# A change to a kernel

A Trainium2 kernel in raw Bass. Each change is traced through the code before it is run; then its result is given, and at the end why.

## The inputs

The reference program's inputs, by name, type and shape:

~~~text
x: float32 [4, 512, 256]
ctx_1024: float32 [4, 512, 256]
L0_ffn_rms_w: float32 [256]
L0_ffn_gate_w: float32 [8, 256]
L0_ffn_W1: float32 [8, 256, 1024]
L0_ffn_b1: float32 [8, 1024]
L0_ffn_W2: float32 [8, 1024, 256]
L0_ffn_b2: float32 [8, 256]
L1_xattn_Wq: float32 [256, 256]
L1_xattn_bq: float32 [256]
L1_xattn_Wk: float32 [256, 256]
L1_xattn_bk: float32 [256]
L1_xattn_Wv: float32 [256, 256]
L1_xattn_bv: float32 [256]
L1_xattn_Wo: float32 [256, 256]
L1_xattn_bo: float32 [256]
L1_ffn_gate_w: float32 [256, 8]
L1_ffn_w1: float32 [8, 256, 1024]
L1_ffn_w2: float32 [8, 1024, 256]
~~~

## The kernel

This version passes the check below. Parts that the changes do not touch are left out, as marked.

~~~python
from contextlib import ExitStack
import concourse.bass as bass
from concourse import mybir
ALU = mybir.AluOpType
ACT = mybir.ActivationFunctionType
AX = mybir.AxisListType
F32 = mybir.dt.float32
F32R = mybir.dt.float32r
BF16 = mybir.dt.bfloat16
I32 = mybir.dt.int32
U32 = mybir.dt.uint32
P = 128
B, T, D = 4, 512, 256
H, HD = 16, 16
E, F = 8, 1024
NT = B * T // P
TB = T // P
DC = D // P
FC = F // P
HG = 4
NG = H // HG
SLOTS = B * NG
STEPS = SLOTS * TB
VW = 32
PAIR = 2
HALF_P = P // 2
QK_ROWS = 3 * HD
# ... lines 28 to 30 left out
SEL_TILES = B * T // P + E - 1
CAP = 2 * T // E
# ... lines 33 to 38 left out
        self.eng, self.sem, self.n = eng, sem, 0
    def link(self, ins):
        self.n += 1
        ins.then_inc(self.sem, 1)
        self.eng.wait_ge(self.sem, self.n)
# ... lines 44 to 50 left out
def first_root(dve, chain, y, x, tmp, scale, eps):
# ... lines 52 to 54 left out
    return dve.tensor_scalar(y.bitcast(I32), u.bitcast(I32), -1.0, RSQRT_MAGIC, ALU.mult, ALU.add)
def rsqrt(dve, chain, y, x, tmp, scale, eps):
    v, u = tmp
    chain.link(first_root(dve, chain, y, x, tmp, scale, eps))
    for _ in range(3):
        chain.link(dve.tensor_tensor(u, y, y, ALU.mult))
        chain.link(dve.scalar_tensor_tensor(u, u, -0.5, v, ALU.mult, ALU.mult))
        chain.link(dve.scalar_tensor_tensor(y, u, 1.5, y, ALU.add, ALU.mult))
# ... lines 63 to 69 stand in the diff
        ins = dve.bn_stats(ln.stats[:, i], m.x[:, i])
    chain.link(ins)
    for i in tiles:
# ... lines 73 to 86 stand in the diff
    for c in range(DC):
        for j in range(TB):
            ins = pe.transpose(to[:, c, j * P:(j + 1) * P], m.ln.xn[b][:, j, c * P:(c + 1) * P], m.ident[:])
    ins.then_inc(m.xt_full, 1)
def keep_turned(dve, m, layer, b, of):
    dve.wait_ge(m.xt_full, b + 1)
    if b == 3:
        dve.wait_ge(m.logits_full, 1)
    to = m.xnt[b % 3]
    if layer == 0:
        dve.wait_ge(m.ln_consts_in, 32)
        ins = dve.tensor_tensor(to, of, m.rms_t[:].unsqueeze(2).to_broadcast([P, DC, T]), ALU.mult)
    else:
        ins = dve.tensor_copy(to, of)
    ins.then_inc(m.xt_copied, 1)
def gate_products(pe, m, b, to, tiles=range(TB)):
    pe.wait_ge(m.xt_copied, b + 1)
    for n, j in enumerate(tiles):
        for c in range(DC):
            ins = pe.matmul(to[:, n * E:(n + 1) * E], m.xnt[b % 3][:, c, j * P:(j + 1) * P], m.gate[:, c], start=(c == 0), stop=(c == DC - 1))
    return ins
def store_normalised(eng, m, dram, b):
    eng.wait_ge(m.xl_ready, b + 1)
    eng.dma_start(dram["xl"][T * b:T * (b + 1)].rearrange("(j p) d -> p j d", p=P), m.ln.xn[b][:]).then_inc(m.xl_stored, 16)
EARLY_AT = ({(60, 1): ("x", 0), (61, 1): ("x", 1), (62, 1): ("x", 2)}, {(40, 1): ("x", 0), (50, 1): ("x", 1)})
GROUPS = 2
GB = B // GROUPS
ROWS = 2 * GB * E
# ... lines 115 to 121 stand in the diff
    chain.link(dve.max_index(s.best_at[:, cols], s.best[:, cols], s.rows[:, r % 2]))
    if r < ROUNDS - 1:
        chain.link(dve.match_replace(s.rows[:, (r + 1) % 2], s.best[:, cols], s.rows[:, r % 2], -1.0))
def weights_for_rows(dve, chain, s):
    chain.link(dve.tensor_reduce(s.top, s.prob, AX.X, ALU.add))
    chain.link(dve.reciprocal(s.top, s.top))
    for h in range(2):
        ins = dve.tensor_tensor(s.prob_j[:, :, h].rearrange("p j b e -> p b j e"), s.prob.rearrange("p (b h j) e -> p h b j e", b=GB, h=2)[:, h],
                                s.top.rearrange("p (b h j) -> p h b j", b=GB, h=2)[:, h].unsqueeze(3).to_broadcast([P, GB, 2, E]), ALU.mult)
    return ins
# ... lines 132 to 138 left out
def attention_schedule(layer):
# ... lines 140 to 164 left out
    if layer == 1:
        for b in range(B):
            last = 16 * b + 19
            put(("at", b, 0), last + 1)
            put(("at", b, 1), last + 1)
            put(("a", b, 0), last + 3, 0)
# ... lines 171 to 177 stand in the diff
    steps = range(-AHEAD, STEPS + 12)
    index = {}
    for job in first + [job for t in steps for pos in range(2) for job, n in pieces.get((t, pos), []) if n == 0]:
        index[job] = len(index)
    for jobs in ended.values():
        jobs.sort(key=lambda job: index[job])
    return first, pieces, ended, steps, index, q_at
# ... lines 185 to 187 left out
        for half in range(2):
# ... lines 189 to 196 left out
def attention(nc, m, layer, dram):
    first, pieces, ended, steps, index, q_at = attention_schedule(layer)
# ... lines 199 to 201 left out
    M_ROWS = QK_ROWS + n_bias
    S_ROWS = M_ROWS + MAX_ROWS
    NV = 2 if layer == 0 else B
    with ExitStack() as ctx:
        def sb(name, shape, dt):
            return ctx.enter_context(nc.sbuf_tensor(f"a{layer}_{name}", shape, dt))
        def sem(name):
            return m.ctx.enter_context(nc.semaphore(f"a{layer}_{name}"))
# ... lines 210 to 213 left out
        probs = sb("probs", [P, 3, HG, T], F32) if layer == 0 else m.probs
# ... lines 215 to 217 left out
        xn = sb("xn", [P, 2, 2, D], F32)
# ... lines 219 to 223 left out
        stats = sb("stats", [P, NT, 6], F32)
        mv = sb("mv", [P, NT, 2], F32)
        rstd = sb("rstd", [P, NT], F32)
        neg_mean = sb("neg_mean", [P, NT], F32)
        tmp = [sb(f"tmp{i}", [P, NT], F32) for i in range(2)]
# ... lines 229 to 239 left out
        else:
# ... lines 241 to 243 left out
            xnt = sb("xnt", [P, 2, DC, 2 * P], F32)
# ... lines 245 to 259 left out
        ln = m.ln = Memory()
        ln.stats, ln.mv, ln.rstd, ln.tmp = stats, mv, rstd, tmp
# ... lines 262 to 265 left out
        m.xl_ready = sem("xl_ready")
        m.xt_full = sem("xt_full")
        m.xt_copied = sem("xt_copied")
        m.logits_full = sem("logits_full")
        m.xl_stored = sem("xl_stored")
# ... lines 271 to 280 left out
        else:
            v_full = sem("v_full")
            m.max_off = sem("max_off")
            m.exp_done = sem("exp_done_sel")
            m.picks_ready = sem("picks_ready")
            m.sel_in = sem("sel_in")
            bo_full = sem("bo_full")
            root_begun = sem("root_begun")
# ... lines 289 to 294 stand in the diff
        q_ready = sem("q_ready")
        q_first = sem("q_first")
        q_stored = [sem(f"q_stored{i}") for i in range(2)]
        loaded = [sem(f"loaded{i}") for i in range(2)]
# ... lines 299 to 302 left out
        misc_free = sem("misc_free")
# ... lines 304 to 307 left out
        st_full = sem("st_full")
        exp_done = sem("exp_done")
        v_ready = sem("v_ready")
        pv_done = sem("pv_done")
# ... lines 312 to 377 left out
        with nc.Block() as block:
            @block.sync
            def _(sp):
# ... lines 381 to 391 left out
                def rows_in_place(dst, scr, b, part, par):
                    g0, g1 = groups(b, part)
                    rows = slice(par * HALF_P, par * HALF_P + QK_ROWS)
                    cols = slice((par * HG * PAIR + PAIR * g0) * T, (par * HG * PAIR + PAIR * g1) * T)
# ... lines 396 to 427 left out
                def load_max(s):
# ... lines 429 to 432 left out
                    for par in range(2):
                        rows = slice(par * HALF_P + M_ROWS, par * HALF_P + S_ROWS)
# ... lines 435 to 490 left out
            def _(pool):
# ... lines 492 to 513 left out
                def values(b):
                    if b >= 2:
                        pool.wait_ge(pv_done, 16 * (b - 1))
# ... lines 517 to 529 left out
                for t in steps:
# ... lines 531 to 539 left out
                    for pos in range(2):
                        for job in ended.get((t, pos), []):
                            if job[0] == "q":
                                queries(job[1])
                            if job[0] == "o" and layer == 0 and job[1] < SLOTS - 1:
                                s = job[1]
                                b, g = s // NG, s % NG
                                pool.wait_ge(misc_free, index[job] + 1)
                                xs = x[:, TB * b:TB * (b + 1), g * HG * HD:(g + 1) * HG * HD]
                                pool.tensor_tensor(xs, xs, att[:, s % 2], ALU.add).then_inc(att_added, 1)
                    if layer == 1:
                        for b in range(B):
                            if t == max(16 * b - 12, -2):
# ... lines 553 to 555 left out
                                pool.tensor_tensor(xs, xs, bo[:].unsqueeze(1).to_broadcast([P, TB, D]), ALU.add).then_inc(att_added, 1)
                if layer == 1:
                    for b in range(GB):
                        cols = slice(TB * b, TB * (b + 1))
                        pool.wait_ge(root_begun, b + 1)
                        y, v, u = rstd[:, cols], tmp[0][:, cols], tmp[1][:, cols]
                        for _ in range(3):
                            chain.link(pool.tensor_tensor(u, y, y, ALU.mult))
                            chain.link(pool.tensor_tensor(u, u, v, ALU.mult))
                            chain.link(pool.tensor_scalar(u, u, -0.5, 1.5, ALU.mult, ALU.add))
# ... lines 566 to 571 stand in the diff
                    s = job[1]
                    pe.wait_ge(neg_ready, s + 1)
                    for qt in range(TB):
                        ins = pe.transpose(misc[0:2 * MAX_ROWS, qt * P:(qt + 1) * P],
                                           neg_max[:, s % 2, qt].rearrange("p a c h -> p (a c h)").bitcast(F32), m.ident[:])
# ... lines 577 to 591 left out
                def job_q1(job, o):
                    i = job[1]
                    if o == 0:
                        pe.wait_ge(misc_free, index["qt", i] + 1)
# ... lines 596 to 611 left out
                def keep_awake(n):
                    for _ in range(n):
                        pe.matmul((ring[:, 0] if layer else m.ps_out)[:, 0:P], m.ident[:], m.ident[:], start=True, stop=True)
                def job_at(job, n):
                    _, b, c = job
                    pe.wait_ge(misc_free, index["o", NG * b + NG - 1] + 1)
# ... lines 618 to 660 left out
                def maxima_scores(n):
# ... lines 662 to 676 left out
                    for par in range(2):
                        rows = slice(par * HALF_P, par * HALF_P + M_ROWS)
                        ins = pe.matmul(to[:, par], qa[rows, b % 2, g, p, qt * P:(qt + 1) * P], ka[rows, b % 2, g, p], start=True, stop=True)
                    ins.then_inc(mx_full, 1)
                def scores(n):
# ... lines 682 to 689 left out
                    for par in range(2):
                        rows = slice(par * HALF_P, par * HALF_P + S_ROWS)
                        ins = pe.matmul(to[:, par], ka[rows, b % 2, g, p, kc * P:(kc + 1) * P], qa[rows, b % 2, g, p], start=True, stop=True)
                    ins.then_inc(st_full, 1)
                def weigh(t, half):
# ... lines 695 to 698 left out
                    cols = slice(half * T // 2, (half + 1) * T // 2)
# ... lines 700 to 712 left out
                def early(t, half):
                    if (t, half) in EARLY_AT[layer]:
                        kind, n = EARLY_AT[layer][t, half]
# ... lines 716 to 749 left out
            def _(act):
# ... lines 751 to 778 left out
                def normed(i, j):
# ... lines 780 to 787 left out
                    nc.scalar.activation(to, of, ACT.Identity, bias=neg_mean[:, k:k + 1], scale=rstd[:, k:k + 1]).then_inc(xn_ready, 1)
# ... lines 789 to 812 left out
                for t in steps:
# ... lines 814 to 817 left out
                    for half in range(2):
                        n = 2 * t + half
                        if 0 <= t < STEPS:
                            act.wait_ge(st_full, n + 1)
                            if t >= 3:
                                act.wait_ge(pv_done, t - 2)
                            nc.scalar.activation(probs[:, t % 3, 2 * half:2 * half + 2], unit("s", n), ACT.Exp, scale=HD ** -0.5).then_inc(exp_done, 1)
                        if half == 1 and t >= TB and t % TB == 0 and t // TB <= SLOTS:
                            s = t // TB - 1
                            if s >= 2:
                                act.wait_ge(misc_full, index["o", s - 2] + 1)
                            act.wait_ge(pv_done, TB * (s + 1))
# ... lines 830 to 832 left out
                        if layer == 1 and (t, half) in TILES_AT:
                            b, j = TILES_AT[t, half]
                            i = TB * b + j
                            if j == 0:
                                act.wait_ge(root_ready, b + 1)
# ... lines 838 to 844 stand in the diff
                        if layer == 1 and (t, half) == (54, 0):
                            act.wait_ge(m.max_off, 1)
                            nc.scalar.activation(sel.prob, sel.work, ACT.Exp).then_inc(m.exp_done, 1)
            @block.vector
            def _(dve):
# ... lines 850 to 856 left out
                def tile_stats(b0, b1):
                    tiles = range(TB * b0, TB * b1)
                    cols = slice(TB * b0, TB * b1)
# ... lines 860 to 868 left out
                    dve.scalar_tensor_tensor(neg_mean[:, cols], mv[:, cols, 0], -1.0, rstd[:, cols], ALU.mult, ALU.mult).then_inc(stats_done, 1)
                def dve_job(job):
                    if job[0] not in ("o", "a", "g", "r", "p", "w"):
                        return
                    dve.wait_ge(misc_full, index[job] + 1)
                    if job[0] == "g":
                        dve.wait_ge(q_ready, 2 * B)
                        dve.tensor_copy(m.logits[:, 2 * job[1]:2 * job[1] + 2], misc[:, 0:2 * E].rearrange("p (n e) -> p n e", e=E)).then_inc(misc_free, 1)
                        if job[1] < 3:
                            return
                        dve.wait_ge(misc_free, index[job] + 1)
                        lg = m.logits[:, 0:GB * TB]
                        chain.link(dve.tensor_reduce(sel.top, lg, AX.X, ALU.max))
                        dve.tensor_tensor(sel.work, lg, sel.top.unsqueeze(2).to_broadcast([P, GB * TB, E]), ALU.subtract).then_inc(m.max_off, 1)
                        return
                    if job[0] == "r":
                        dve.tensor_copy(sel.rows[:, 0], misc[0:ROWS, 0:T // 2]).then_inc(misc_free, 1)
                        dve.wait_ge(misc_free, index[job] + 1)
                        return
                    if job[0] == "p":
                        dve.tensor_copy(sel.picks, misc[:, 0:2 * ROWS].rearrange("p (w h n) -> p w h n", w=2, h=2)).then_inc(misc_free, 1)
                        return
                    if job[0] == "w":
                        other = [misc[:, what * GB * E:(what + 1) * GB * E] for what in range(2)]
                        better_half(dve, chain, m, sel, 0, other).then_inc(misc_free, 1)
# ... lines 894 to 919 left out
                def maxima(n):
# ... lines 921 to 926 left out
                    if w == 7:
# ... lines 928 to 932 left out
                        dve.scalar_tensor_tensor(neg_max[:, s % 2, :, :, 1], src, -1.0, neg_max[:, s % 2, :, :, 0].bitcast(F32),
                                                 ALU.mult, ALU.subtract).then_inc(neg_ready, 1)
# ... lines 935 to 941 left out
                else:
                    added(1)
                    tile_stats(1, 2)
                    for i in range(2):
                        dve.wait_ge(misc_free, index["q", i] + 1)
# ... lines 947 to 955 left out
                for t in steps:
                    for half in range(2):
# ... lines 958 to 965 left out
                        if layer == 1 and (t, half) in STATS_AT:
                            b, n = STATS_AT[t, half]
                            if n == 0:
                                dve.wait_ge(misc_free, index["a", b, 1] + 1)
# ... lines 970 to 973 left out
                            elif n == 2:
                                for i in range(TB * b, TB * (b + 1)):
                                    ins = dve.bn_aggr(mv[:, i], stats[:, i])
                                chain.link(ins)
                            else:
                                cols = slice(TB * b, TB * (b + 1))
                                first_root(dve, chain, rstd[:, cols], mv[:, cols, 1], [z[:, cols] for z in tmp], *NORM[1]).then_inc(root_begun, 1)
                        if layer == 1 and (t, half) == (55, 0):
                            dve.wait_ge(m.exp_done, 1)
                            weights_for_rows(dve, chain, sel).then_inc(m.picks_ready, 1)
# ... lines 984 to 992 stand in the diff
    if layer == 1:
        m.between.close()
def moe_top1(nc, m, dram):
# ... lines 996 to 1001 stand in the diff
    m.ctx_t = kept("ctx_t", [P, B, DC, T], F32)
    m.wq, m.wv, m.wo = (kept(f"w{c}", [P, DC, D], F32) for c in "qvo")
    m.bqk = kept("bqk", [P, 2, DC], F32)
    m.bv_t = kept("bv_t", [P, DC], F32)
    m.bo = kept("bo", [P, D], F32)
    with ExitStack() as ctx:
        def sb(name, shape, dt):
            return ctx.enter_context(nc.sbuf_tensor(f"e0_{name}", shape, dt))
        def sem(name):
            return m.ctx.enter_context(nc.semaphore(f"e0_{name}"))
        x = m.x
        ln = m.ln = Memory()
        ln.xn = {3: sb("xn", [P, TB, D], F32)[:]}
# ... lines 1015 to 1018 left out
        before = sb("before", [P, E, E], F32)
# ... lines 1020 to 1024 left out
        stats = sb("stats", [P, NT, 6], F32)
        mv = sb("mv", [P, NT, 2], F32)
        rstd = sb("rstd", [P, NT], F32)
        tmp = [sb(f"tmp{i}", [P, NT], F32) for i in range(2)]
        ln.stats, ln.mv, ln.rstd, ln.tmp = stats, mv, rstd, tmp
        logits = m.logits
        prob = sb("prob", [P, NT, E], F32)
        work = sb("work", [P, NT, E], F32)
        top = sb("top", [P, NT], F32)
# ... lines 1034 to 1042 left out
        which = sb("which", [P, SEL_TILES, E], F32)
# ... lines 1044 to 1053 left out
        token = sb("token", [P, SEL_TILES], F32)
# ... lines 1055 to 1067 left out
        max_off = sem("max_off")
        exp_done = sem("exp_done")
# ... lines 1070 to 1104 left out
        with nc.Block() as block:
# ... lines 1106 to 1127 left out
            def _(pool):
                def gather(n):
                    if n >= n_tiles:
                        return
                    if n >= 2:
                        pool.wait_ge(xst_full, n - 1)
                    pool.indirect_dma_start(xs[:, n % 2], None, dram["xl"], bass.IndirectOffsetOnAxis(from_row[:, n:n + 1], 0)).then_inc(xs_in[n % 2], 16)
# ... lines 1135 to 1143 left out
            def _(act):
# ... lines 1145 to 1179 left out
                def turn_of_loop(it, ks=range(2)):
                    for k in ks:
# ... lines 1182 to 1184 left out
                        for half in range(2):
                            act.wait_ge(h_full, 2 * n + half + 1)
                            for q in range(4):
                                fc = 4 * half + q
# ... lines 1189 to 1193 left out
            def _(pe):
                def keep_awake(n):
                    for _ in range(n):
                        pe.matmul(m.ps_st[:, 3, 0:P], m.ident[:], m.ident[:], start=True, stop=True)
# ... lines 1198 to 1256 left out
                def turn_of_loop(it, ks=range(2)):
                    for k in ks:
# ... lines 1259 to 1261 left out
                        for half in range(2):
                            wait_from(pe, hid_ready, 8 * n - 12 + 4 * half)
                            for q in range(4):
                                fc = 4 * half + q
# ... lines 1266 to 1283 left out
            def _(dve):
# ... lines 1285 to 1341 left out
                dve.tensor_tensor(xst[:, 0], turned, weight.to_broadcast([P, DC, P]), ALU.mult).then_inc(xst_ready, 1)
                def turn_of_loop(it, ks=range(2)):
                    for k in ks:
                        n = it * 2 + k
                        if not isinstance(n, int) or n + 1 < n_tiles:
                            dve.wait_ge(xst_full, n + 2)
                            dve.tensor_tensor(xst[:, 1 - k], turned, weight.to_broadcast([P, DC, P]), ALU.mult).then_inc(xst_ready, 1)
# ... lines 1349 to 1353 left out
def moe_top_k(nc, m, dram):
    with ExitStack() as ctx:
        def sb(name, shape, dt):
            return ctx.enter_context(nc.sbuf_tensor(f"e1_{name}", shape, dt))
        def sem(name):
            return m.ctx.enter_context(nc.semaphore(f"e1_{name}"))
        x = m.x
        N = GROUPS * E
        W = GB * CAP
        GT = GB * TB
        HALF = DC * F
        sums = sb("sums", [P, NT, D], F32)
        ln = m.ln = Memory()
        ln.xn = {b: sb(f"xn{b}", [P, TB, D], F32)[:] for b in range(GB, B)}
        zero = sb("zero", [P, D], F32)
        ln.stats = sb("stats", [P, NT, 6], F32)
        ln.mv = sb("mv", [P, NT, 2], F32)
        ln.rstd = sb("rstd", [P, NT], F32)
        ln.tmp = [sb(f"tmp{i}", [P, NT], F32) for i in range(2)]
        sel = Memory()
        sel.work = sb("work", [P, GT, E], F32)[:]
        sel.prob = sb("prob", [P, GT, E], F32)[:]
        sel.top = sb("top", [P, GT], F32)[:]
        sel.prob_j = sb("prob_j", [P, 2, 2, GB, E], F32)[:]
        sel.rows = sb("rows", [ROWS, 2, T // 2], F32)[:]
        sel.best = sb("best", [ROWS, CAP], F32)[:]
        sel.best_at = sb("best_at", [ROWS, CAP], U32)[:]
        sel.best_tok = sb("best_tok", [ROWS, CAP], F32)[:]
# ... lines 1382 to 1388 stand in the diff
        hf = sb("hf", [P, 4, W], F32)
        hr = sb("hr", [P, 2, FC, W], F32R)
        ys = sb("ys", [P, 2, GB, D], F32)
        half_b = sb("half_b", [P, 2, TB, D], BF16)
        zero_set = sem("zero_set")
# ... lines 1394 to 1402 stand in the diff
        h_copied = sem("h_copied")
        h_split = sem("h_split")
        y_full = sem("y_full")
# ... lines 1406 to 1410 left out
        out_stored = sem("out_stored")
        dve_chain = sem("dve_chain")
        y_bank = (m.ps_out, m.ps_misc)
# ... lines 1414 to 1420 stand in the diff
                def load_weights(i, part):
                    cols = slice(part * HALF, (part + 1) * HALF)
                    sp.dma_start(wf[:, cols], dram["w1"][i % E, :, cols]).then_inc(w_in[part], 16)
                def load_sum(b):
                    sp.dma_start(sums[:, TB * b:TB * (b + 1)], dram["acc"][b * T:(b + 1) * T].rearrange("(j p) d -> p j d", p=P)).then_inc(sum_in[b], 16)
                def store_out(b):
                    sp.wait_ge(out_ready, b + 1)
# ... lines 1428 to 1439 stand in the diff
                        for b in range(GB):
                            load_sum(b)
                    if i == E + 6:
# ... lines 1443 to 1453 left out
            def _(pool):
                def gather(i):
                    e, b0 = i % E, GB * (i // E)
                    if i == E:
                        pool.wait_ge(routed, 1)
                        pool.wait_ge(m.xl_stored, 16 * B)
                    for b in range(GB):
                        pool.indirect_dma_start(xg[:, i % 2, b], None, dram["xl"], bass.IndirectOffsetOnAxis(m.token[:, e, b0 + b:b0 + b + 1], 0)).then_inc(gathered[i % 2], 16)
                def scatter(i):
                    e, b0 = i % E, GB * (i // E)
                    if e:
                        pool.wait_ge(y_added[1 - i % 2], 16 * GB * ((i + 1) // 2))
                    for b in range(GB):
                        pool.wait_ge(y_copied, GB * i + b + 1)
                        done = y_added[i % 2] if i < N - 1 else last_added[b]
                        pool.indirect_dma_start(dram["acc"], bass.IndirectOffsetOnAxis(m.token[:, e, b0 + b:b0 + b + 1], 0), ys[:, i % 2, b], None,
                                                compute_op=ALU.add).then_inc(done, 16)
# ... lines 1471 to 1481 stand in the diff
                        pool.wait_ge(x_full, i + 1)
                        gather(i + 2)
                    if i:
                        scatter(i - 1)
                    if i + 1 < E:
                        second_low(i + 1)
                scatter(N - 1)
            @block.scalar
            def _(act):
                def weights_high(i):
                    for part in range(2):
                        act.wait_ge(w_in[part], 16 * (i + 1))
                        cols = slice(part * HALF, (part + 1) * HALF)
                        nc.scalar.copy(wr[i % 2][0][:, cols], wf[:, cols]).then_inc(w_hi[part], 1)
                for i in range(N):
                    for fc in range(FC):
                        act.wait_ge(h_full, FC * i + fc + 1)
                        bank = m.ps_st[:, fc % 4, 0:W]
                        nc.scalar.activation(hr[:, 0, fc], bank, ACT.Gelu_apprx_tanh)
# ... lines 1501 to 1521 stand in the diff
                    if i:
                        pe.wait_ge(x_split, i)
                    for c in range(DC):
# ... lines 1525 to 1531 stand in the diff
                    k = i % 2
                    pe.wait_ge(w_lo[0], i + 1)
                    pe.wait_ge(x_split, i + 1)
                    for fc in range(FC):
                        if FC * i + fc >= 4:
                            pe.wait_ge(h_copied, FC * i + fc - 3)
                        for c in range(DC):
                            for wp, xp in terms:
# ... lines 1540 to 1550 stand in the diff
                            pe.transpose(ps_sel[:, ROWS:2 * ROWS], sel.best_tok, m.ident[0:ROWS, 0:ROWS]).then_inc(picks_turned, 1)
                        if i == DONE_IN and fc == 6:
                            pe.wait_ge(m.picks_ready, 5)
# ... lines 1554 to 1569 stand in the diff
                            pe.wait_ge(y_copied, GB * (i - 1) + b + 1)
                        for fc in range(FC):
                            if b == 0:
                                pe.wait_ge(h_split, FC * i + fc + 1)
                            for hp, wp in terms:
# ... lines 1575 to 1580 stand in the diff
                def split_x(i):
                    dve.wait_ge(x_full, i + 1)
                    chain.link(dve.tensor_copy(xt[:, 0], ps_x))
                    dve.tensor_tensor(xt[:, 1], ps_x, xt[:, 0].bitcast(F32), ALU.subtract).then_inc(x_split, 1)
                def first_low(i):
                    dve.wait_ge(w_hi[0], i + 1)
                    dve.tensor_tensor(wr[i % 2][1][:, 0:HALF], wf[:, 0:HALF], wr[i % 2][0][:, 0:HALF].bitcast(F32), ALU.subtract).then_inc(w_lo[0], 1)
                def second_low(i):
                    dve.wait_ge(w_hi[1], i + 1)
                    dve.tensor_tensor(wr[i % 2][1][:, HALF:], wf[:, HALF:], wr[i % 2][0][:, HALF:].bitcast(F32), ALU.subtract).then_inc(w_lo[1], 1)
                def weighted(i, b):
                    if b == 0 and i >= 2:
# ... lines 1593 to 1622 stand in the diff
                        if i == DONE_IN and fc == 6:
                            dve.wait_ge(picks_turned, 3)
                            other = [ps_sel[:, T // 2 + what * GB * E:T // 2 + (what + 1) * GB * E] for what in range(2)]
                            better_half(dve, chain, m, sel, 1, other).then_inc(routed, 1)
# ... lines 1627 to 1644 stand in the diff
                        if ROUNDS_IN[i][1] == ROUNDS:
                            dve.tensor_scalar(sel.best_tok, sel.best_at, m.row_base[:, 1:2], None, ALU.add).then_inc(m.picks_ready, 1)
                    weighted(i, 1)
                    if E + 4 <= i < E + 4 + GB:
# ... lines 1649 to 1651 left out
def setup(nc, ctx, dram):
# ... lines 1653 to 1655 left out
    m.logits = ctx.enter_context(nc.sbuf_tensor("logits", [P, NT, E], F32))
    m.token = ctx.enter_context(nc.sbuf_tensor("token", [P, E, B], U32))
# ... lines 1658 to 1662 left out
    m.xnt = [ctx.enter_context(nc.sbuf_tensor(f"xnt{b}", [P, DC, T], F32))[:] for b in range(3)]
    m.x = ctx.enter_context(nc.sbuf_tensor("x_res", [P, NT, D], F32))
    m.ident = ctx.enter_context(nc.sbuf_tensor("ident", [P, P], F32))
# ... lines 1666 to 1668 left out
    m.ps_st = m.ps_ring[:, 2:6]
    m.ps_out = ctx.enter_context(nc.psum_tensor("ps_out", [P, 512], F32))
    m.ps_misc = ctx.enter_context(nc.psum_tensor("ps_misc", [P, 512], F32))
    m.ident_in = ctx.enter_context(nc.semaphore("ident_in"))
    for name, shape in (("q_scr", (B, 3, D, T)), ("k_scr", (B, 3, D, T)),
                        ("ys", (B * T + SEL_TILES * P, D)), ("xl", (B * T, D)), ("acc", (B * T, D))):
        dram[name] = nc.dram_tensor(f"scratch_{name}", shape, F32).ap()
# ... lines 1676 to 1716 left out
def laid_out(np, i):
# ... lines 1718 to 1727 left out
    b1 = np.asarray(i["L0_ffn_b1"]).reshape(E, FC, P).transpose(0, 2, 1)
# ... lines 1729 to 1741 left out
def kernel(**inputs):
# ... lines 1743 to 1747 left out
    arrays, dram = {}, {}
    for name, a in {**laid_out(np, inputs), **shape_constants(np)}.items():
        arrays[f"in_{name}"] = a
        dram[name] = nc.dram_tensor(f"in_{name}", a.shape, _mybir.dt.from_np(a.dtype), kind="ExternalInput").ap()
    dram["out"] = nc.dram_tensor("out_x", (B, T, D), F32, kind="ExternalOutput").ap()
    program(nc, dram)
    return run(nc, [arrays], core_ids=[0]).results[0]["out_x"]
~~~

## The check

Each version is built for the chip and then run in the instruction-level simulator with its race detector on. The run must end, and the outputs must be finite and agree with the reference within bounds. A version can fail by a data race, a semaphore race, a deadlock, NaN or inf, wrong values, a read of memory that it has not written, or a refusal by the build. The simulator fills memory that was never written with NaN and refuses most reads of bytes that still belong to an earlier tile.

## Change 1, to the kernel above

~~~diff
--- before.py
+++ after.py
@@ -63,7 +63,13 @@
 class Memory:
     pass
 NORM = ((1.0 + RMS_EPS, LN_EPS * RMS_EPS), (1.0, LN_EPS))
-def statistics(dve, chain, m, layer, b0, b1):
+def normal_tiles(dve, m, b0, b1):
+    ln = m.ln
+    for b in range(b0, b1):
+        for i in range(TB * b, TB * (b + 1)):
+            ins = dve.tensor_scalar(ln.xn[b][:, i % TB], m.x[:, i], ln.mv[:, i, 0:1], ln.rstd[:, i:i + 1], ALU.subtract, ALU.mult)
+        ins.then_inc(m.xl_ready, 1)
+def normalise(dve, chain, m, layer, b0, b1):
     ln = m.ln
     tiles, cols = range(TB * b0, TB * b1), slice(TB * b0, TB * b1)
     for i in tiles:
@@ -73,14 +79,6 @@
         ins = dve.bn_aggr(ln.mv[:, i], ln.stats[:, i])
     chain.link(ins)
     rsqrt(dve, chain, ln.rstd[:, cols], ln.mv[:, cols, 1], [z[:, cols] for z in ln.tmp], *NORM[layer])
-def normal_tiles(dve, m, b0, b1):
-    ln = m.ln
-    for b in range(b0, b1):
-        for i in range(TB * b, TB * (b + 1)):
-            ins = dve.tensor_scalar(ln.xn[b][:, i % TB], m.x[:, i], ln.mv[:, i, 0:1], ln.rstd[:, i:i + 1], ALU.subtract, ALU.mult)
-        ins.then_inc(m.xl_ready, 1)
-def normalise(dve, chain, m, layer, b0, b1):
-    statistics(dve, chain, m, layer, b0, b1)
     normal_tiles(dve, m, b0, b1)
 def turn_normalised(pe, m, b, to):
     pe.wait_ge(m.xl_ready, b + 1)
@@ -115,7 +113,7 @@
 ROUNDS = CAP // 8
 STATS_AT = {(26, 0): (0, 0), (26, 1): (0, 1), (27, 0): (0, 2), (27, 1): (0, 3), (42, 0): (1, 0), (42, 1): (1, 1), (43, 0): (1, 2), (43, 1): (1, 3)}
 TILES_AT = {(38, 0): (0, 0), (38, 1): (0, 1), (39, 0): (0, 2), (39, 1): (0, 3), (46, 0): (1, 0), (46, 1): (1, 1), (47, 0): (1, 2), (47, 1): (1, 3)}
-ROUNDS_AT = {57: (0, 1), 58: (1, 3), 59: (3, 5), 60: (5, 7), 61: (7, 9), 62: (9, 11), 63: (11, 13), 65: (13, 15), 69: (15, 16)}
+ROUNDS_AT = {57: (0, 1), 58: (1, 3), 59: (3, 5), 60: (5, 7), 61: (7, 9), 62: (9, 11), 63: (11, 13), 65: (13, 16)}
 def pick(dve, chain, s, r):
     cols = slice(8 * r, 8 * r + 8)
     chain.link(dve.max(s.best[:, cols], s.rows[:, r % 2]))
@@ -171,7 +169,7 @@
             put(("a", b, 1), last + 5, 0)
         for n, t in enumerate((45, 46, 51, 53)):
             put(("g", n), t, 0)
-        for kind, t in (("r", 57), ("p", 73), ("w", 74)):
+        for kind, t in (("r", 57), ("p", 68), ("w", 69)):
             put((kind, 0), t, 0)
     for jobs in pieces.values():
         jobs.sort(key=lambda job: -job[1])
@@ -289,6 +287,8 @@
             root_ready = sem("root_ready")
             m.w_in = [sem(f"w_in{i}") for i in range(2)]
             m.w_hi = [sem(f"w_hi{i}") for i in range(2)]
+            m.w_lo = [sem(f"w_lo{i}") for i in range(2)]
+            m.gathered = [sem(f"gathered{i}") for i in range(2)]
             bo_ready = sem("bo_ready")
         rows_in = [sem(f"rows_in{i}") for i in range(2)]
         vaug_set = sem("vaug_set")
@@ -566,6 +566,12 @@
                             chain.link(pool.tensor_tensor(y, y, u, ALU.mult))
                         chain.link(pool.tensor_tensor(tmp[0][:, cols], mv[:, cols, 0], rstd[:, cols], ALU.mult))
                         pool.tensor_scalar(neg_mean[:, cols], tmp[0][:, cols], -1.0, None, ALU.mult).then_inc(root_ready, 1)
+                    pool.wait_ge(m.xl_stored, 16 * GB)
+                    pool.wait_ge(pv_done, STEPS)
+                    pool.wait_ge(misc_free, index["w", 0] + 1)
+                    for e in range(2):
+                        for b in range(GB):
+                            pool.indirect_dma_start(m.xg[:, e, b], None, dram["xl"], bass.IndirectOffsetOnAxis(m.token[:, e, b:b + 1], 0)).then_inc(m.gathered[e], 16)
             @block.tensor
             def _(pe):
                 def job_m(job, n):
@@ -838,7 +844,7 @@
                             ins = nc.scalar.activation(ln.xn[b][:, j], x[:, i], ACT.Identity, bias=neg_mean[:, i:i + 1], scale=rstd[:, i:i + 1])
                             if j == TB - 1:
                                 ins.then_inc(m.xl_ready, 1)
-                        if layer == 1 and (t, half) in ((STEPS, 1), (STEPS + 5, 0)):
+                        if layer == 1 and (t, half) in ((STEPS, 1), (STEPS + 5, 1)):
                             part = int(t > STEPS)
                             act.wait_ge(m.w_in[part], 16)
                             nc.scalar.copy(m.wr[0][0][:, part * DC * F:(part + 1) * DC * F], m.wf[:, part * DC * F:(part + 1) * DC * F]).then_inc(m.w_hi[part], 1)
@@ -984,9 +990,13 @@
                         if layer == 1 and half == 0 and t in ROUNDS_AT:
                             for r in range(*ROUNDS_AT[t]):
                                 pick(dve, chain, sel, r)
-                            if t == 69:
+                            if t == 65:
                                 dve.wait_ge(m.sel_in, 32)
                                 dve.tensor_scalar(sel.best_tok, sel.best_at, m.row_base[:, 0:1], None, ALU.add).then_inc(m.picks_ready, 1)
+                        if layer == 1 and (t, half) == (70, 0):
+                            dve.wait_ge(st_full, 2 * STEPS)
+                            dve.wait_ge(m.w_hi[0], 1)
+                            dve.tensor_tensor(m.wr[0][1][:, 0:DC * F], m.wf[:, 0:DC * F], m.wr[0][0][:, 0:DC * F].bitcast(F32), ALU.subtract).then_inc(m.w_lo[0], 1)
                         if (t, half) in EARLY_AT[layer]:
                             kind, n = EARLY_AT[layer][t, half]
                             keep_turned(dve, m, layer, n, unit(kind, n))
@@ -996,6 +1006,7 @@
     m.ka, m.qa = (m.ctx.enter_context(nc.sbuf_tensor(f"a1_{name}", [P, 2, NG, PAIR, T], F32R)) for name in ("ka", "qa"))
     m.probs = m.ctx.enter_context(nc.sbuf_tensor("a1_probs", [P, 3, HG, T], F32))
     m.wf = m.probs[:].rearrange("p a h t -> p (a h t)")[:, HG * T:]
+    m.xg = m.probs[:, 0].rearrange("p h t -> p (h t)")[:, 0:2 * GB * D].rearrange("p (e b d) -> p e b d", e=2, b=GB)
     m.wr = [[z[:, f].rearrange("p g a t -> p (g a t)") for f in range(2)] for z in (m.ka, m.qa)]
     def kept(name, shape, dt):
         return m.between.enter_context(nc.sbuf_tensor(f"a1_{name}", shape, dt))
@@ -1382,7 +1393,7 @@
         sel.picks = sb("picks", [P, 2, 2, GB * E], F32)[:]
         sel.first = sb("first", [P, GB * E], F32)[:]
         sel.token_f = sb("token_f", [P, GB * E], F32)[:]
-        xg = sb("xg", [P, 2, GB, D], F32)
+        xg = m.xg
         xt = sb("xt", [P, 2, DC, W], F32R)
         wf = m.wf
         wr = m.wr
@@ -1394,9 +1405,7 @@
         zeroed = sem("zeroed")
         picks_turned = sem("picks_turned")
         routed = sem("routed")
-        gathered = [sem(f"gathered{i}") for i in range(2)]
-        w_in, w_hi = m.w_in, m.w_hi
-        w_lo = [sem(f"w_lo{i}") for i in range(2)]
+        w_in, w_hi, w_lo, gathered = m.w_in, m.w_hi, m.w_lo, m.gathered
         x_full = sem("x_full")
         x_split = sem("x_split")
         h_full = sem("h_full")
@@ -1414,7 +1423,7 @@
         ps_x = m.ps_max[:, 0].rearrange("p (c n) -> p c n", c=DC)
         ps_sel = m.ps_max[:, 1]
         DONE_IN = E - 2
-        ROUNDS_IN = {1: (0, 2), 2: (2, 6), 3: (6, 10), 4: (10, 13), 5: (13, 16)}
+        ROUNDS_IN = {3: (0, 5), 4: (5, 11), 5: (11, 16)}
         with nc.Block() as block:
             @block.sync
             def _(sp):
@@ -1428,12 +1437,13 @@
                     sp.dma_start(dram["out"][b].rearrange("(j p) d -> p j d", p=P), x[:, TB * b:TB * (b + 1)]).then_inc(out_stored, 16)
                 sp.wait_ge(zero_set, 1)
                 sp.dma_start(dram["acc"].rearrange("(n p) d -> p n d", p=P), zero[:].unsqueeze(1).to_broadcast([P, NT, D])).then_inc(zeroed, 16)
-                for b in range(GB, B):
-                    store_normalised(sp, m, dram, b)
                 for i in range(1, N):
                     for part in range(2):
                         sp.wait_ge(w_lo[part], i)
                         load_weights(i, part)
+                    if i == 1:
+                        for b in range(GB, B):
+                            store_normalised(sp, m, dram, b)
                     if i == E + 3:
                         for k in range(2):
                             sp.wait_ge(y_added[k], 16 * GB * (E // 2))
@@ -1471,11 +1481,7 @@
                 def second_low(i):
                     pool.wait_ge(w_hi[1], i + 1)
                     pool.tensor_tensor(wr[i % 2][1][:, HALF:], wf[:, HALF:], wr[i % 2][0][:, HALF:].bitcast(F32), ALU.subtract).then_inc(w_lo[1], 1)
-                pool.wait_ge(m.xl_stored, 16 * GB)
-                gather(0)
                 pool.memset(zero[:], 0.0).then_inc(zero_set, 1)
-                gather(1)
-                second_low(0)
                 pool.wait_ge(zeroed, 16)
                 for i in range(N):
                     if i + 2 < N:
@@ -1501,21 +1507,22 @@
                         if FC * i + fc >= 4:
                             act.wait_ge(h_split, FC * i + fc - 3)
                         nc.scalar.activation(hf[:, fc % 4], bank, ACT.Gelu_apprx_tanh).then_inc(h_copied, 1)
+                        if i == 2 and fc == FC - 1:
+                            act.wait_ge(m.max_off, 2)
+                            nc.scalar.activation(sel.prob, sel.work, ACT.Exp).then_inc(m.exp_done, 1)
                     if i + 1 < N:
                         weights_high(i + 1)
-                    if i == 0:
-                        act.wait_ge(m.max_off, 2)
-                        nc.scalar.activation(sel.prob, sel.work, ACT.Exp).then_inc(m.exp_done, 1)
             @block.tensor
             def _(pe):
                 def keep_awake(n):
                     for _ in range(n):
                         pe.matmul(m.ps_st[:, 3, 0:P], m.ident[:], m.ident[:], start=True, stop=True)
-                def turn_tiles(b):
+                def turn_tiles(n):
+                    b, c = GB + n // DC, n % DC
                     pe.wait_ge(m.xl_ready, b + 1)
-                    for c in range(DC):
-                        for j in range(TB):
-                            ins = pe.transpose(y_bank[c][:, j * P:(j + 1) * P], ln.xn[b][:, j, c * P:(c + 1) * P], m.ident[:])
+                    pe.wait_ge(m.xt_copied, GB + n)
+                    for j in range(TB):
+                        ins = pe.transpose(ps_sel[:, j * P:(j + 1) * P], ln.xn[b][:, j, c * P:(c + 1) * P], m.ident[:])
                     ins.then_inc(m.xt_full, 1)
                 def turn(i):
                     pe.wait_ge(gathered[i % 2], 16 * GB * (i // 2 + 1))
@@ -1525,7 +1532,7 @@
                         for b in range(GB):
                             ins = pe.transpose(ps_x[:, c, b * P:(b + 1) * P], xg[:, i % 2, b, c * P:(c + 1) * P], m.ident[:])
                     ins.then_inc(x_full, 1)
-                keep_awake(80)
+                keep_awake(12)
                 turn(0)
                 terms = ((0, 0), (1, 0), (0, 1))
                 for i in range(N):
@@ -1540,11 +1547,17 @@
                                 ins = pe.matmul(m.ps_st[:, fc % 4, 0:W], wr[k][wp][:, c * F + fc * P:c * F + (fc + 1) * P], xt[:, xp, c],
                                                 start=(c == 0 and (wp, xp) == (0, 0)), stop=(c == DC - 1 and (wp, xp) == (0, 1)))
                         ins.then_inc(h_full, 1)
-                        if i == 0 and fc == 2:
-                            turn_tiles(GB)
-                        if i == 0 and fc == 6:
-                            pe.wait_ge(m.xt_copied, GB + 1)
-                            turn_tiles(GB + 1)
+                        if i == 1 and fc == 6:
+                            turn_tiles(0)
+                        if i == 2 and fc == 3:
+                            pe.wait_ge(m.xt_copied, GB + 4)
+                            for b in range(GB, B):
+                                gate_products(pe, m, b, ps_sel[:, TB * E * (b - GB):TB * E * (b - GB + 1)]).then_inc(m.logits_full, 1)
+                        if i == 3 and fc == 2:
+                            pe.wait_ge(m.picks_ready, 3)
+                            for j in range(2):
+                                ins = pe.transpose(ps_sel[0:ROWS, T // 2 + j * P:T // 2 + (j + 1) * P], sel.prob_j[:, j].rearrange("p h b e -> p (h b e)"), m.ident[:])
+                            ins.then_inc(picks_turned, 1)
                         if i == DONE_IN and fc == 3:
                             pe.wait_ge(m.picks_ready, 4)
                             pe.transpose(ps_sel[:, 0:ROWS], sel.best, m.ident[0:ROWS, 0:ROWS])
@@ -1554,16 +1567,10 @@
                             for what in range(2):
                                 ins = pe.matmul(ps_sel[:, T // 2 + what * GB * E:T // 2 + (what + 1) * GB * E], m.turned[:], sel.picks[:, what, 1], start=True, stop=True)
                             ins.then_inc(picks_turned, 1)
-                    if i == 1:
-                        pe.wait_ge(m.picks_ready, 3)
-                        for j in range(2):
-                            ins = pe.transpose(ps_sel[0:ROWS, T // 2 + j * P:T // 2 + (j + 1) * P], sel.prob_j[:, j].rearrange("p h b e -> p (h b e)"), m.ident[:])
-                        ins.then_inc(picks_turned, 1)
                     if i + 1 < N:
                         turn(i + 1)
-                    if i == 0:
-                        for b in range(GB, B):
-                            gate_products(pe, m, b, ps_sel[:, TB * E * (b - GB):TB * E * (b - GB + 1)]).then_inc(m.logits_full, 1)
+                    if i == 1:
+                        turn_tiles(1)
                     pe.wait_ge(w_lo[1], i + 1)
                     for b in range(GB):
                         if i:
@@ -1575,6 +1582,8 @@
                                 ins = pe.matmul(y_bank[b][:, 0:D], hr[:, hp, fc, b * P:(b + 1) * P], wr[k][wp][:, HALF + fc * D:HALF + (fc + 1) * D],
                                                 start=(fc == 0 and (hp, wp) == (0, 0)), stop=(fc == FC - 1 and (hp, wp) == (0, 1)))
                         ins.then_inc(y_full, 1)
+                        if i == 1:
+                            turn_tiles(2 + b)
             @block.vector
             def _(dve):
                 chain = Counter(dve, dve_chain)
@@ -1593,30 +1602,39 @@
                         dve.wait_ge(y_added[i % 2], 16 * GB * (i // 2))
                     dve.wait_ge(y_full, GB * i + b + 1)
                     dve.tensor_scalar(ys[:, i % 2, b], y_bank[b][:, 0:D], m.gate_w[:, GB * (i // E) + b, i % E:i % E + 1], None, ALU.mult).then_inc(y_copied, 1)
-                def keep_tiles(b):
-                    dve.wait_ge(m.xt_full, b + 1)
-                    for c in range(DC):
-                        ins = dve.tensor_copy(m.xnt[b % 3][:, c], y_bank[c][:])
-                    ins.then_inc(m.xt_copied, 1)
+                def keep_tiles(n):
+                    b, c = GB + n // DC, n % DC
+                    dve.wait_ge(m.xt_full, GB + n + 1)
+                    dve.tensor_copy(m.xnt[b % 3][:, c], ps_sel).then_inc(m.xt_copied, 1)
                 def total(b):
                     dve.wait_ge(sum_in[b], 16)
                     if b >= 2:
                         dve.wait_ge(out_ready, b - 1)
                     chain.link(dve.tensor_copy(half_b[:, b % 2], sums[:, TB * b:TB * (b + 1)]))
                     dve.tensor_tensor(x[:, TB * b:TB * (b + 1)], x[:, TB * b:TB * (b + 1)], half_b[:, b % 2], ALU.add).then_inc(out_ready, 1)
-                first_low(0)
-                statistics(dve, chain, m, 1, GB, B)
                 split_x(0)
-                normal_tiles(dve, m, GB, B)
+                second_low(0)
                 for i in range(N):
-                    if i == 1:
-                        dve.wait_ge(m.exp_done, 2)
-                        weights_for_rows(dve, chain, sel).then_inc(m.picks_ready, 1)
                     for fc in range(FC):
                         dve.wait_ge(h_copied, FC * i + fc + 1)
                         dve.tensor_tensor(hr[:, 1, fc], hf[:, fc % 4], hr[:, 0, fc].bitcast(F32), ALU.subtract).then_inc(h_split, 1)
-                        if i == 0 and fc in (2, 6):
-                            keep_tiles(GB + fc // 4)
+                        if i == 0:
+                            ins = dve.bn_stats(ln.stats[:, GT + fc], x[:, GT + fc])
+                            if fc == FC - 1:
+                                chain.link(ins)
+                        if i == 1 and fc == 7:
+                            keep_tiles(0)
+                        if i == 2 and fc == 1:
+                            keep_tiles(3)
+                        if i == 2 and fc == 5:
+                            dve.wait_ge(m.logits_full, GB)
+                            lg = m.logits[:, GT:]
+                            chain.link(dve.tensor_copy(lg, ps_sel[:, 0:GT * E].rearrange("p (n e) -> p n e", e=E)))
+                            chain.link(dve.tensor_reduce(sel.top, lg, AX.X, ALU.max))
+                            dve.tensor_tensor(sel.work, lg, sel.top.unsqueeze(2).to_broadcast([P, GT, E]), ALU.subtract).then_inc(m.max_off, 1)
+                        if i == 3 and fc == 4:
+                            dve.wait_ge(picks_turned, 1)
+                            chain.link(dve.tensor_copy(sel.rows[:, 0], ps_sel[0:ROWS, T // 2:T]))
                         if i == DONE_IN and fc == 3:
                             dve.wait_ge(picks_turned, 2)
                             dve.tensor_copy(sel.picks, ps_sel[:, 0:2 * ROWS].rearrange("p (w h n) -> p w h n", w=2, h=2)).then_inc(m.picks_ready, 1)
@@ -1627,18 +1645,24 @@
                     if i + 1 < N:
                         split_x(i + 1)
                         first_low(i + 1)
+                    if i == 0:
+                        cols = slice(GT, NT)
+                        for j in range(GT, NT):
+                            ins = dve.bn_aggr(ln.mv[:, j], ln.stats[:, j])
+                        chain.link(ins)
+                        rsqrt(dve, chain, ln.rstd[:, cols], ln.mv[:, cols, 1], [z[:, cols] for z in ln.tmp], *NORM[1])
+                    if i == 1:
+                        keep_tiles(1)
+                    if i == 2:
+                        dve.wait_ge(m.exp_done, 2)
+                        weights_for_rows(dve, chain, sel).then_inc(m.picks_ready, 1)
                     weighted(i, 0)
+                    if i == 1:
+                        keep_tiles(2)
+                    if i == 0:
+                        normal_tiles(dve, m, GB, B)
                     if E <= i + 1 < N:
                         second_low(i + 1)
-                    if i == 0:
-                        dve.wait_ge(m.logits_full, GB)
-                        lg = m.logits[:, GT:]
-                        chain.link(dve.tensor_copy(lg, ps_sel[:, 0:GT * E].rearrange("p (n e) -> p n e", e=E)))
-                        chain.link(dve.tensor_reduce(sel.top, lg, AX.X, ALU.max))
-                        dve.tensor_tensor(sel.work, lg, sel.top.unsqueeze(2).to_broadcast([P, GT, E]), ALU.subtract).then_inc(m.max_off, 1)
-                    if i == 1:
-                        dve.wait_ge(picks_turned, 1)
-                        chain.link(dve.tensor_copy(sel.rows[:, 0], ps_sel[0:ROWS, T // 2:T]))
                     if i in ROUNDS_IN:
                         for r in range(*ROUNDS_IN[i]):
                             pick(dve, chain, sel, r)
~~~

### Trace

1. Hunks in order.
- `statistics` folded into `normalise`; `normal_tiles` moved up unchanged.
- `ROUNDS_AT` ends at t=65; jobs "p" and "w" move from 73/74 to 68/69, touching `misc`, `sel.best_tok`, `sel.picks`, `m.token`.
- `m.w_lo` and `m.gathered` are created in attention layer 1.
- Pool issues the first four gathers at the end of attention, into `m.xg`.
- The second ACT weight copy moves from (69,0) to (69,1).
- DVE computes the first low half at (70,0) into `wr[0][1]`.
- `m.xg` aliases slot 0 of `m.probs`; the old `xg` buffer goes.
- `ROUNDS_IN` becomes 3, 4, 5.
- SP stores `xl` for b=2,3 after the i=1 weight loads.
- Pool loses `gather(0)`, `gather(1)`, `second_low(0)`.
- ACT's Exp moves to i=2, fc=7.
- PE turns tiles one c at a time through `ps_sel`; gating moves to i=2, row transposes to i=3.
- DVE spreads statistics, copies and softmax over i=0..3.

2. Rounds. Does every pick still run once? In attention: 1+2·6+3 = 16, with (13,16) at t=65. In `moe_top_k`: 5+6+5 = 16. `if t == 65` increments `m.picks_ready` to 2 before t=68. The new end (11,16) still equals `ROUNDS`, so the fourth increment falls in i=5, ahead of PE's `wait_ge(m.picks_ready, 4)` at i=6. Closed.

3. Moved "p" and "w". For b=3, `last` = 67, so "a" jobs sit at 70 and 72; "w" at 69 now precedes them. `index` is rebuilt from the same schedule, and waits use `index[job] + 1`, so counts follow the new order. A similar mixing already exists: ("g",3) at 53 lies between b=2's "at" at 52 and its "a" at 54. The bodies of the PE jobs are left out.

4. `m.xg` against attention's probabilities. STEPS = 16·4 = 64; the last step t=63 uses slot 63%3 = 0, the very slot being overwritten. Could the gather land under PE's last read? `pool.wait_ge(pv_done, STEPS)` asks for 64, and ACT's `wait_ge(pv_done, t - 2)` shows one increment per step, so all reads and the exp write of slot 0 are finished. `xg` takes 2·2·256 = 1024 of the slot's 2048 elements; `wf` starts at HG*T = 2048. No overlap.

5. Gather indices and source. `m.token` for b=0,1 comes from `better_half(...).then_inc(misc_free, 1)` in "w"; Pool waits `index["w", 0] + 1`. The same function ending in `routed` guards the second half's gather, so the same completion covers the token write. `xl` rows are covered by `xl_stored` at 32, the full sum of two 16-increments. Each `gathered[e]` reaches 32, and `turn` waits 16·2·(0+1) = 32 for i=0 and 1. Gather(2) follows `x_full` ≥ 1, so slot 0 is free and the count goes on to 64.

6. Low half at (70,0). `wr[0][1]` is `ka[:, 1]`, read by b=3's scores. `st_full` ≥ 128 means the final score matmul has completed; the Trainium skill's TensorE page states that matmuls start and complete in program order, so earlier score readers are finished too. `w_hi[0]` ≥ 1 comes from ACT at (64,1), after `w_in[0]`, so `wf` and `wr[0][0]` are ready. The operands match `first_low`.

7. `w_lo[1]` is incremented by DVE (0), Pool (1..7), then DVE. Could two increments be unordered? Pool's `second_low(1)` needs `w_hi[1]` ≥ 2, from ACT after `w_in[1]` ≥ 32, which SP loads only after `w_lo[1]` ≥ 1. Each increment is behind the previous one. The old Pool call's work is taken by DVE's `second_low(0)` with its own `w_hi[1]` wait.

8. Iteration 0. `bn_stats` covers GT+fc = 8..15; only the last is linked. Are the earlier seven finished when `bn_aggr` starts? VectorE's queue is FIFO with other DVE instructions and waits between them, and the link waits for the last result. `rsqrt` ends in a link before `normal_tiles`, which raises `xl_ready` to 3 and 4 after `weighted(0, 0)`. PE's y product for b=0 needs only `w_lo[1]` ≥ 1 and `h_split`, so no circle exists. SP's stores follow loads needing `w_lo` ≥ 1; its next loads wait behind those stores.

9. Turns in iterations 1 and 2, with `xt_full` and `xt_copied` starting at 2.
- n=0: PE after fc 6 needs copied 2, sets full 3; DVE at fc 7 copies, copied 3.
- n=1: PE after `turn(2)` needs 3, sets 4; DVE after `split_x(2)` and `first_low(2)`, copied 4.
- n=2: PE after y b=0 needs 4, sets 5; DVE copies after `weighted(1, 0)`, copied 5.
- n=3: PE after y b=1 needs 5, sets 6; DVE copies at i=2, fc=1, copied 6.
DVE's `split_x(2)` needs `x_full` 3, which PE gives before n=1's wait; n=0's copy precedes it. No wait points backwards. Every `ps_sel` rewrite follows its read, so that bank never has two engines at once. `xnt[2]` and `xnt[0]` receive [P,512] per c.

10. Gating. PE after i=2, fc 3 needs copied 6, already given at fc 1. Each two-matmul group finishes before the next starts, so the bank-wide bit clear loses no open sum. DVE reads at fc 5 after `logits_full` 2. ACT's Exp comes after fc 7's `h_copied`, so DVE can finish fc 6 and 7 meanwhile; `max_off` 2 was raised at fc 5. DVE's `first_low(3)` needs ACT's `weights_high(3)`, behind Exp, which needs nothing later from DVE. `picks_ready` 3 follows; PE at i=3, fc 2 then writes `ps_sel[0:32, 256:512]`, and DVE reads at fc 4 after `picks_turned` 1. Rounds follow in i=3.

11. Token half. `gather(8)` at Pool's i=6 waits for `routed`, from DVE at i=6, fc 6, and `xl_stored` 64 from stores issued long before. The scatters it holds back (5 onward) are not awaited by DVE before fc 6: `weighted(5, 0)` needs scatter 3. Closed.

12. Forecast: no fault is found. The riskiest new access is the gather into slot 0 of `m.probs`, closed by `pool.wait_ge(pv_done, STEPS)`. The residual doubt is in the unprinted bodies of "p", "w" and "at" after the reordering. The version is expected to pass.

Verdict before the run: it passes the check (chance of passing: 82 in 100).

### Result

The version passed the check.

## Why change 1 passed

A near version failed with a data race:

~~~text
RaceCondition: Single-core race (core 0)
READ(e1_xt) without proper synchronization with prior op WRITE(e1_xt) which is DVE instruction #847, but this READ is only synchronized with DVE instructions through #846.
Prior Instruction I-10946 : DVE TensorCopy wait:S[e1_x_full]>=2 out=[dt.float32r@e1_xt_set:[[1024, 128], [1, 512]]] in=[dt.float32@ps_ring_set:[[3072, 128], [1, 512]]]  update:S[e1_dve_chain]++1
Current Instruction I-10948 : DVE TensorTensor wait:S[e1_dve_chain]>=2 out=[dt.float32r@e1_xt_set+512:[[1024, 128], [1, 512]]] in=[dt.float32@ps_ring_set:[[3072, 128], [1, 512]], dt.float32@e1_xt_set:[[1024, 128], [1, 512]]] op=AluOpType.subtract  update:S[e1_x_split]++1
~~~

From that version to this one (the hunks that bear on the fault; 9 others are left out):

~~~diff
--- before.py
+++ after.py
@@ -1617,10 +1620,20 @@
                         dve.tensor_tensor(hr[:, 1, fc], hf[:, fc % 4], hr[:, 0, fc].bitcast(F32), ALU.subtract).then_inc(h_split, 1)
                         if i == 0:
-                            stats = dve.bn_stats(ln.stats[:, GT + fc], x[:, GT + fc])
-                        if i == 1 and fc == 6:
-                            keep_tiles(GB)
-                        if i == 2 and fc == 3:
-                            dve.wait_ge(m.exp_done, 2)
-                            weights_for_rows(dve, chain, sel).then_inc(m.picks_ready, 1)
+                            ins = dve.bn_stats(ln.stats[:, GT + fc], x[:, GT + fc])
+                            if fc == FC - 1:
+                                chain.link(ins)
+                        if i == 1 and fc == 7:
+                            keep_tiles(0)
+                        if i == 2 and fc == 1:
+                            keep_tiles(3)
+                        if i == 2 and fc == 5:
+                            dve.wait_ge(m.logits_full, GB)
+                            lg = m.logits[:, GT:]
+                            chain.link(dve.tensor_copy(lg, ps_sel[:, 0:GT * E].rearrange("p (n e) -> p n e", e=E)))
+                            chain.link(dve.tensor_reduce(sel.top, lg, AX.X, ALU.max))
+                            dve.tensor_tensor(sel.work, lg, sel.top.unsqueeze(2).to_broadcast([P, GT, E]), ALU.subtract).then_inc(m.max_off, 1)
+                        if i == 3 and fc == 4:
+                            dve.wait_ge(picks_turned, 1)
+                            chain.link(dve.tensor_copy(sel.rows[:, 0], ps_sel[0:ROWS, T // 2:T]))
                         if i == DONE_IN and fc == 3:
                             dve.wait_ge(picks_turned, 2)
@@ -1634,5 +1647,4 @@
                         first_low(i + 1)
                     if i == 0:
-                        chain.link(stats)
                         cols = slice(GT, NT)
                         for j in range(GT, NT):
~~~

It holds because the last `bn_stats` is linked on the spot: `if fc == FC - 1:` then `chain.link(ins)`, before `split_x(1)` runs. The rule is in the code: `link` raises `self.n`, attaches the increment to the instruction it is given, and waits for that total. The total proves that instruction complete only if no unlinked increment on the same semaphore was issued earlier.

In the near version `stats = dve.bn_stats(...)` was issued in the fc loop, but `chain.link(stats)` came only after `split_x(1)` and `first_low(1)`. The copy in `split_x(0)` brings `dve_chain` to 1. The last `bn_stats`, earlier in the queue, carries an increment that Python attached later, and brings it to 2. The copy in `split_x(1)` was linked as number 2, so its wait for 2 could be met by `bn_stats` alone. That is the message: I-10946 writes `e1_xt` and updates `dve_chain`, and I-10948 waits `S[e1_dve_chain]>=2` yet is ordered only through #846, likely that `bn_stats`.

In this version `bn_stats` is number 2 and is awaited at once, and the copy is number 3. The Trainium skill's VectorE page says the per-op flush does not make a same-engine read-after-write safe. The near version on a chip: not run.

The trace in hindsight. The forecast was right. Step 8 came nearest: it noted that the last `bn_stats` is linked and that "the link waits for the last result". It did not ask which increments could satisfy the next link in `split_x(1)`, so it passed the place where the near version broke without counting `dve_chain`: 1, 2, then 3. Step 3 rested on left-out code of the PE jobs "p", "w" and "at"; step 5 took the token write from `better_half`, also left out. The pass settles those doubts for the checker only. The risk named in step 12, the gather into `m.probs`, is indeed closed by `pool.wait_ge(pv_done, STEPS)`.

To carry over. When an instruction is linked to a running counter semaphore after other instructions have been issued and linked, count the increments in issue order: an early instruction given a late increment can satisfy a wait meant for a later one.
